# Layer-normalised causal attention plus top-four routed and shared experts, with residual

A Trainium2 kernel in raw Bass, and a series of changes to it. Each change is traced through the code, then its result is given.

The kernel runs six phases in turn: it prepares the weights, normalises and projects, routes, attends, runs the experts and combines. Each phase opens its own stack of buffers, and all but the last pass results on through DRAM scratch such as `q_d`, `y_d` and `att_d`, or through kept tensors such as `s.pos4`. Inside a phase each engine has its own instruction stream, mostly a `Fori` loop over pairs of chunks or tiles with double buffers chosen by `p`. Inside a phase, order between engines comes from semaphores: a producer increments one on completion, and a consumer waits for a count, mostly computed from the loop index. Routing turns the top-four choices into positions and slot offsets, the Pool engine scatters and gathers rows by them, and `combine` sums attention, shared and weighted routed results.

## The inputs

The reference program's inputs, by name, type and shape:

~~~text
L0_attn_x: float32 [4, 1024, 256]
L0_attn_Wq: float32 [256, 256]
L0_attn_bq: float32 [256]
L0_attn_Wk: float32 [256, 256]
L0_attn_bk: float32 [256]
L0_attn_Wv: float32 [256, 256]
L0_attn_bv: float32 [256]
L0_attn_Wo: float32 [256, 256]
L0_attn_bo: float32 [256]
L0_ffn_gate_w: float32 [16, 256]
L0_ffn_w_gate: float32 [16, 256, 176]
L0_ffn_w_up: float32 [16, 256, 176]
L0_ffn_w_down: float32 [16, 176, 256]
L0_ffn_sw_gate: float32 [256, 352]
L0_ffn_sw_up: float32 [256, 352]
L0_ffn_sw_down: float32 [352, 256]
~~~

## The kernel

This version passes the check below. Parts that the changes do not touch are left out, as marked.

~~~python
from contextlib import ExitStack
import concourse.bass as bass
from concourse import mybir
F32 = mybir.dt.float32
F16 = mybir.dt.float16
BF16 = mybir.dt.bfloat16
I32 = mybir.dt.int32
U32 = mybir.dt.uint32
ALU = mybir.AluOpType
ACT = mybir.ActivationFunctionType
AX = mybir.AxisListType
P = 128
XS = 64.0
WS = 256.0
HS = 8.0
PASSES = [(0, 0), (0, 1), (1, 0)]
Q_TERMS = [0, 0, 0, 1, 1, 2]
K_TERMS = [0, 1, 2, 0, 1, 0]
MASKED = -1e30
LN_EPS = 1e-5
def token_mixer_with_experts(nc, x, wq, bq, wk, bk, wv, bv, wo, bo,
                             gate_w, w_gate, w_up, w_down, sw_gate, sw_up, sw_down, out):
    B, N, D = x.shape
    T = B * N
    E, _, I = w_gate.shape
    SH = sw_gate.shape[1] // I
    EW = E + SH
    H, DK = 16, D // 16
    TOPK = 4
    HC = D // P
    IP = I // 2
    TT = T // P
    CH = 512
    NCH = T // CH
    TPC = CH // P
    HG = H // 4
    NG = B * HG
    KT = N // P
    QC = N // CH
    UT = T * TOPK // P + E
    RS = UT * P
    STK = len(Q_TERMS) * DK
    STM = STK + 3
# ... lines 44 to 46 left out
    xrow_d = nc.dram_tensor("xrow_d", (T, 2 * D), F16).ap()
    xcol_d = nc.dram_tensor("xcol_d", (TT, P, 4 * P), F16).ap()
    q_d = nc.dram_tensor("q_d", (3, D, T), BF16).ap()
    k_d = nc.dram_tensor("k_d", (3, D, T), BF16).ap()
    v_d = nc.dram_tensor("v_d", (T, H, 2 * DK), F32).ap()
    att_d = nc.dram_tensor("att_d", (T, D), F32).ap()
    shared_d = nc.dram_tensor("shared_d", (T, D), F32).ap()
    slot_d = nc.dram_tensor("slot_d", (RS, 1), I32).ap()
    y_d = nc.dram_tensor("y_d", (RS, D), F32).ap()
    keep = ExitStack()
    with keep:
        def alloc(ctx):
            def sb(name, shape, dt=F32):
                return ctx.enter_context(nc.sbuf_tensor(name, shape, dt))
            def ps(name, shape, dt=F32):
                return ctx.enter_context(nc.psum_tensor(name, shape, dt))
            def sem(name):
                return ctx.enter_context(nc.semaphore(name))
# ... lines 65 to 75 left out
        wk4 = sb("wk4", [P, TT, TOPK])
        pos4 = sb("pos4", [P, TT * TOPK], I32)
        tile_e = sb("tile_e", [1, UT], I32)
        weights_and_constants(nc, locals())
        normalise_and_project(nc, locals())
        route(nc, locals())
        attention(nc, locals())
        experts(nc, locals())
        combine(nc, locals())
def wait_apart(eng, sem, value, passed):
    eng.wait_ge(sem, value)
    eng.sem_inc(passed, 1)
class Shapes:
    def __init__(self, names):
        self.__dict__.update(names)
def weights_and_constants(nc, names):
    s = Shapes(names)
    D, E, EW, I, IP, HC, HG, DK = s.D, s.E, s.EW, s.I, s.IP, s.HC, s.HG, s.DK
    with ExitStack() as ctx:
        sb, ps, sem = s.alloc(ctx)
        NB = 3
# ... lines 97 to 115 left out
        def _(sp):
            for e in range(EW):
                n = e % NB
                if e >= NB:
                    sp.wait_ge(lo_made, 2 * (e - NB + 1))
                g, u, d = sources(e)
                sp.dma_start(gu[:, n, :, 0, :], g).then_inc(gu_in[n], 16)
                sp.dma_start(gu[:, n, :, 1, :], u).then_inc(gu_in[n], 16)
                sp.dma_start(dn[:, n], d).then_inc(gu_in[n], 16)
        @block.gpsimd
        def _(pool):
            pool.memset(s.woP[:, :, :], 0.0).then_inc(wo_clear, 1)
            for t in (s.ident16, s.identb, s.ident, s.maskq, s.maskk):
                last = pool.memset(t[:, :], 0.0)
            last.then_inc(const_set, 1)
            pool.wait_ge(const_set, 1)
            for t in (s.ident16, s.identb, s.ident):
                pool.affine_select(out=t[:, :], in_=t[:, :], compare_op=ALU.not_equal, fill=1.0, base=0,
                                   pattern=[[-1, P]], channel_multiplier=1)
            pool.affine_select(out=s.maskq[:, :], in_=s.maskq[:, :], compare_op=ALU.is_ge, fill=MASKED, base=0,
                               pattern=[[-1, P]], channel_multiplier=1)
            pool.affine_select(out=s.maskk[:, :], in_=s.maskk[:, :], compare_op=ALU.is_ge, fill=MASKED, base=0,
                               pattern=[[1, P]], channel_multiplier=-1).then_inc(const_made, 1)
            pool.wait_ge(wo_clear, 1)
            for hg in range(HG):
                for h in range(4):
                    r = (4 * hg + h) * DK
                    pool.dma_start(s.woP[32 * h:32 * h + DK, hg, :], s.wo[r:r + DK, :]).then_inc(wo_in, 16)
            pool.dma_start(s.woP[DK:DK + 1, 0, :], s.bo.rearrange("(a n) -> a n", a=1)).then_inc(wo_in, 16)
            pool.wait_ge(wo_in, 16 * (4 * HG + 1))
            pool.wait_ge(const_made, 1)
        @block.scalar
        def _(act):
            for e in range(EW):
                n = e % NB
                act.wait_ge(gu_in[n], 48 * (e // NB + 1))
                act.activation(s.gu_w[:, e, 0].rearrange("p c (a i) -> p c a i", a=2), gu[:, n], ACT.Copy,
                               scale=WS).then_inc(hi_made, 1)
                act.activation(s.dn_w[:, e, 0], dn[:, n], ACT.Copy, scale=WS).then_inc(hi_made, 1)
        @block.vector
        def _(dve):
            for e in range(EW):
                n = e % NB
                dve.wait_ge(hi_made, 2 * e + 1)
                dve.scalar_tensor_tensor(out=s.gu_w[:, e, 1].rearrange("p c (a i) -> p c a i", a=2), in0=gu[:, n],
                                         scalar=WS, in1=s.gu_w[:, e, 0].rearrange("p c (a i) -> p c a i", a=2),
                                         op0=ALU.mult, op1=ALU.subtract).then_inc(lo_made, 1)
                dve.wait_ge(hi_made, 2 * e + 2)
                dve.scalar_tensor_tensor(out=s.dn_w[:, e, 1], in0=dn[:, n], scalar=WS, in1=s.dn_w[:, e, 0],
                                         op0=ALU.mult, op1=ALU.subtract).then_inc(lo_made, 1)
def normalise_and_project(nc, names):
    s = Shapes(names)
    D, E, HC, H, DK, TT, TPC, CH, NCH = s.D, s.E, s.HC, s.H, s.DK, s.TT, s.TPC, s.CH, s.NCH
    MO = D // P
    with ExitStack() as ctx:
# ... lines 171 to 178 left out
        X = sb("X", [P, 2, TPC, D])
        XN = sb("XN", [P, 2, TPC, D])
        XR = sb("XR", [P, 2, TPC, 2, D], F16)
        XT = sb("XT", [P, 2, TPC, 2, HC, P], F16)
# ... lines 183 to 189 left out
        F = sb("F", [P, 4, CH])
        R1 = sb("R1", [P, 4, CH])
        F3 = sb("F3", [P, 4, 3, CH], BF16)
        V = sb("V", [P, TPC, H, 2 * DK])
        tp = [ps(f"tp{i}", [P, 2, 4 * P], F16) for i in range(2)]
        qk = [ps(f"qk{i}", [P, CH]) for i in range(2)]
        vp = [ps(f"vp{i}", [P, 2, D]) for i in range(2)]
        lg = ps("lg", [P, TPC, E])
        gt = ps("gt", [P, HC, E])
        sp_passed = sem("sp_passed"); dve_passed = sem("dve_passed")
        w_in = sem("w_in"); b_in = sem("b_in"); w_hi = sem("w_hi"); w_lo = sem("w_lo"); v_ones = sem("v_ones")
        gt_done = sem("gt_done"); gt_out = sem("gt_out")
        x_in = [sem("x_in0"), sem("x_in1")]
        stats = sem("stats"); aggr = sem("aggr"); ve_done = sem("ve_done"); rv_done = sem("rv_done"); rstd_done = sem("rstd_done")
        nw_done = sem("nw_done"); xn_done = sem("xn_done"); xhi = sem("xhi"); xlo = sem("xlo")
        turned = sem("turned"); xt_done = sem("xt_done")
        qk_done = sem("qk_done"); f_done = sem("f_done"); f1_done = sem("f1_done"); r1_done = sem("r1_done")
        f2_done = sem("f2_done"); f3_done = sem("f3_done"); v_done = sem("v_done"); v_out = sem("v_out")
        lg_done = sem("lg_done"); lg_out = sem("lg_out")
        xr_st = sem("xr_st"); xt_st = sem("xt_st"); qk_st = sem("qk_st"); v_st = sem("v_st")
        block = ctx.enter_context(nc.Block())
        def load_x(eng, p, src):
            eng.dma_start(X[:, p], src.rearrange("(j p) d -> p j d", p=P)).then_inc(x_in[p], 16)
        @block.sync
        def _(sp):
            for i, w in enumerate((s.wq, s.wk, s.wv)):
                sp.dma_start(w32[:, i], w.rearrange("(c p) n -> p c n", p=P)).then_inc(w_in, 16)
            sp.dma_start(g32[:, :], s.gate_w).then_inc(b_in, 16)
            for i, b in enumerate((s.bq, s.bk)):
                sp.dma_start(bqk[:, i, :], b.rearrange("(m p) -> p m", p=P),
                             allow_slow_non_contiguous=True).then_inc(b_in, 16)
            sp.dma_start(bvb[:, :], s.bv.rearrange("(a n) -> a n", a=1).broadcast_to([P, D])).then_inc(b_in, 16)
            with sp.Fori(0, NCH // 2) as cc:
                for p in range(2):
                    c = cc * 2 + p
                    t0 = c * CH
                    sp.wait_ge(xlo, TPC * (c + 1))
                    sp.dma_start(s.xrow_d[bass.ds(t0, CH), :].rearrange("(j p) d -> p j d", p=P),
                                 XR[:, p].rearrange("p j a d -> p j (a d)")).then_inc(xr_st, 16)
                    sp.wait_ge(xt_done, TPC * (c + 1))
                    sp.dma_start(s.xcol_d[bass.ds(c * TPC, TPC)].rearrange("j p f -> p j f"),
                                 XT[:, p].rearrange("p j a c t -> p j (a c t)")).then_inc(xt_st, 16)
                    for i, (src, dst) in enumerate(((0, s.q_d), (0, s.q_d), (1, s.k_d), (1, s.k_d))):
                        m = i % MO
                        wait_apart(sp, f3_done, 4 * c + i + 1, sp_passed)
                        sp.dma_start(dst[:, m * P:(m + 1) * P, bass.ds(t0, CH)].rearrange("a p t -> p a t"),
                                     F3[:, i]).then_inc(qk_st, 16)
                    wait_apart(sp, v_out, 2 * c + 2, sp_passed)
                    sp.dma_start(s.v_d[bass.ds(t0, CH)].rearrange("(j p) h e -> p j (h e)", p=P),
                                 V[:, :].rearrange("p j h e -> p j (h e)")).then_inc(v_st, 16)
            sp.wait_ge(xr_st, 16 * NCH)
            sp.wait_ge(xt_st, 16 * NCH)
            sp.wait_ge(qk_st, 64 * NCH)
            sp.wait_ge(v_st, 16 * NCH)
        @block.gpsimd
        def _(pool):
            load_x(pool, 0, s.xf[0:CH, :])
            load_x(pool, 1, s.xf[CH:2 * CH, :])
            pool.memset(V[:, :, :, DK:2 * DK], 1.0).then_inc(v_ones, 1)
            with pool.Fori(0, NCH // 2 - 1) as cc:
                for p in range(2):
                    c = cc * 2 + p
                    pool.wait_ge(xn_done, TPC * (c + 1))
                    load_x(pool, p, s.xf[bass.ds((c + 2) * CH, CH), :])
        @block.scalar
        def _(act):
            act.wait_ge(w_in, 48)
            for i in range(3):
                act.activation(w16[:, i, 0], w32[:, i], ACT.Copy, scale=WS).then_inc(w_hi, 1)
            act.wait_ge(gt_out, 1)
            act.activation(g16[:, 0], gT32[:, :, :], ACT.Copy, scale=WS).then_inc(w_hi, 1)
            act.wait_ge(b_in, 64)
            with act.Fori(0, NCH // 2) as cc:
                for p in range(2):
                    c = cc * 2 + p
                    act.wait_ge(rv_done, c + 1)
                    act.activation(rstd[:, p], rv[:, :], ACT.Sqrt, scale=XS * XS).then_inc(rstd_done, 1)
                    for j in range(TPC):
                        act.wait_ge(xn_done, TPC * c + j + 1)
# ... lines 269 to 279 left out
                    for i in range(4):
                        act.wait_ge(qk_done, 4 * c + i + 1)
                        if i == 0:
                            act.wait_ge(f3_done, 4 * c)
                        act.activation(F[:, i], qk[i % 2][:, :], ACT.Identity, scale=1.0 / (XS * WS),
                                       bias=bqk[:, i // 2, i % MO:i % MO + 1]).then_inc(f_done, 1)
# ... lines 286 to 291 left out
                    act.activation(s.logits[:, bass.ds(c * TPC, TPC), :], lg[:, :, :], ACT.Copy,
                                   scale=1.0 / (XS * WS)).then_inc(lg_out, 1)
        @block.vector
        def _(dve):
# ... lines 296 to 300 left out
            for i in range(3):
                dve.wait_ge(w_hi, i + 1)
                dve.scalar_tensor_tensor(out=w16[:, i, 1], in0=w32[:, i], scalar=WS, in1=w16[:, i, 0],
                                         op0=ALU.mult, op1=ALU.subtract).then_inc(w_lo, 1)
            dve.wait_ge(w_hi, 4)
            dve.scalar_tensor_tensor(out=g16[:, 1], in0=gT32[:, :, :], scalar=WS, in1=g16[:, 0],
                                     op0=ALU.mult, op1=ALU.subtract).then_inc(w_lo, 1)
            dve.wait_ge(b_in, 64)
            dve.wait_ge(v_ones, 1)
            with dve.Fori(0, NCH // 2) as cc:
                for p in range(2):
                    c = cc * 2 + p
                    dve.wait_ge(x_in[p], (cc + 1) * 16)
                    for j in range(TPC):
                        dve.bn_stats(st6[:, j], X[:, p, j]).then_inc(stats, 1)
                    for j in range(TPC):
                        wait_apart(dve, stats, TPC * c + j + 1, dve_passed)
                        dve.bn_aggr(mv[:, j], st6[:, j]).then_inc(aggr, 1)
                    dve.wait_ge(aggr, TPC * (c + 1))
                    dve.tensor_scalar(re_[:, :], mv[:, :, 1], LN_EPS, None, ALU.add).then_inc(ve_done, 1)
                    dve.wait_ge(ve_done, c + 1)
                    dve.reciprocal(rv[:, :], re_[:, :]).then_inc(rv_done, 1)
                    dve.wait_ge(rstd_done, c + 1)
                    newton(c, 0, dve.tensor_tensor(nw[:, 0], rstd[:, p], rstd[:, p], ALU.mult))
                    newton(c, 1, dve.tensor_tensor(nw[:, 1], nw[:, 0], re_[:, :], ALU.mult))
                    newton(c, 2, dve.tensor_scalar(nw[:, 2], nw[:, 1], -0.5 / (XS * XS), 1.5, ALU.mult, ALU.add))
                    newton(c, 3, dve.tensor_tensor(rfin[:, :], rstd[:, p], nw[:, 2], ALU.mult))
                    for j in range(TPC):
                        dve.tensor_scalar(XN[:, p, j], X[:, p, j], mv[:, j, 0:1], rfin[:, j:j + 1],
                                          ALU.subtract, ALU.mult).then_inc(xn_done, 1)
                    for j in range(TPC):
                        dve.wait_ge(xhi, TPC * c + j + 1)
                        dve.tensor_tensor(XR[:, p, j, 1], XN[:, p, j], XR[:, p, j, 0], ALU.subtract).then_inc(xlo, 1)
                    for i in range(4):
                        dve.wait_ge(f1_done, 4 * c + i + 1)
                        dve.tensor_tensor(R1[:, i], F[:, i], F3[:, i, 0], ALU.subtract).then_inc(r1_done, 1)
                        dve.wait_ge(f2_done, 4 * c + i + 1)
                        dve.tensor_tensor(F3[:, i, 2], R1[:, i], F3[:, i, 1], ALU.subtract).then_inc(f3_done, 1)
                    for i in range(2):
                        dve.wait_ge(v_done, 2 * c + i + 1)
                        if i == 0:
                            dve.wait_ge(v_st, 16 * c)
                        dve.scalar_tensor_tensor(
                            out=V[:, 2 * i:2 * i + 2, :, 0:DK],
                            in0=vp[i][:, :, :].rearrange("p j (h e) -> p j h e", h=H), scalar=1.0 / (XS * WS),
                            in1=bvb[:, :].rearrange("p (a h e) -> p a h e", a=1, h=H).broadcast_to([P, 2, H, DK]),
                            op0=ALU.mult, op1=ALU.add).then_inc(v_out, 1)
        @block.tensor
        def _(pe):
# ... lines 350 to 354 left out
            with pe.Fori(0, NCH // 2) as cc:
                for p in range(2):
# ... lines 357 to 375 left out
                    for i in range(4):
                        w, m = i // MO, i % MO
                        pe.wait_ge(f_done, 4 * c if i < 2 else 4 * c + i - 1)
                        n = 0
                        for a, b in PASSES:
# ... lines 381 to 385 left out
                    for i in range(2):
                        pe.wait_ge(v_out, 2 * c)
                        for j in range(2):
                            n = 0
# ... lines 390 to 395 left out
def route(nc, names):
    s = Shapes(names)
    TT, E, TOPK, UT, RS = s.TT, s.E, s.TOPK, s.UT, s.RS
    with ExitStack() as ctx:
# ... lines 400 to 443 left out
        def per_token(t):
            return t[:, :].rearrange("p (t a) -> p t a", a=1).broadcast_to([P, TT, E])
        @block.gpsimd
        def _(pool):
            pool.memset(zslot[:, :], 0).then_inc(c0, 1)
            pool.memset(ones[:, :], 1.0)
            pool.memset(zero[:, :], 0.0)
            pool.iota(iota_e[:, :], [[1, E]], base=0, channel_multiplier=0, allow_small_or_imprecise_dtypes=True)
            pool.iota(iota_u[:, :], [[1, UT]], base=0, channel_multiplier=0, allow_small_or_imprecise_dtypes=True)
            pool.iota(tok[:, :], [[P, TT]], base=0, channel_multiplier=1).then_inc(c0, 1)
            pool.wait_ge(c0, 2)
            pool.affine_select(out=tri[:, :], in_=ones[:, :], compare_op=ALU.is_gt, fill=0.0, base=0,
                               pattern=[[1, P]], channel_multiplier=-1).then_inc(const, 1)
            pool.dma_start(s.slot_d.rearrange("(p r) a -> p (r a)", p=P), zslot[:, :]).then_inc(zeroed, 16)
            pool.wait_ge(zeroed, 16)
            pool.wait_ge(routed, 1)
            for i in range(TT * TOPK):
                pool.indirect_dma_start(s.slot_d, bass.IndirectOffsetOnAxis(ap=slot_i[:, i:i + 1], axis=0),
                                        tok[:, i // TOPK:i // TOPK + 1], None).then_inc(scattered, 16)
            pool.wait_ge(scattered, 16 * TT * TOPK)
        @block.scalar
        def _(act):
            act.wait_ge(step, 2)
            act.activation(ex[:, :, :], sh[:, :, :], ACT.Exp).then_inc(expd, 1)
        @block.tensor
        def _(pe):
            pe.wait_ge(const, 1)
            pe.wait_ge(mm, 1)
            pe.matmul(rank_p[:, :, :], tri[:, :], chosen[:, :, :], start=True, stop=True).then_inc(mm, 1)
            pe.matmul(cnt_p[:, :, :], ones[:, :], chosen[:, :, :], start=True, stop=True).then_inc(mm, 1)
        @block.vector
        def _(dve):
            done = [0]
            def then(ins):
                done[0] += 1
                ins.then_inc(step, 1)
                dve.wait_ge(step, done[0])
# ... lines 481 to 496 left out
            then(dve.tensor_tensor(s.wk4[:, :, :], top8[:, :, 0:TOPK],
                                   trec[:, :].rearrange("p (t a) -> p t a", a=1).broadcast_to([P, TT, TOPK]), ALU.mult))
            for k in range(TOPK):
                then(dve.tensor_tensor(hot[:, k], idxf[:, :, k:k + 1].broadcast_to([P, TT, E]),
                                       iota_e[:, :].rearrange("p (a e) -> p a e", a=1).broadcast_to([P, TT, E]),
                                       ALU.is_equal))
            then(dve.tensor_tensor(m2[:, 0], hot[:, 0], hot[:, 1], ALU.add))
            then(dve.tensor_tensor(m2[:, 1], hot[:, 2], hot[:, 3], ALU.add))
            then(dve.tensor_tensor(chosen[:, :, :], m2[:, 0], m2[:, 1], ALU.add))
            dve.tensor_copy(m2[:, 0], chosen[:, :, :]).then_inc(mm, 1)
            dve.wait_ge(mm, 3)
            for e in range(E):
                last = dve.tensor_tensor_scan(csum[:, e], cnt_p[:, :, e], zero[:, :], 0.0, ALU.add, ALU.add)
            then(last)
            then(dve.tensor_tensor(exc[:, :, :], csum[:, :, :], cnt_p[:, :, :].rearrange("p t e -> p e t"), ALU.subtract))
            then(dve.tensor_scalar(total_i[:, :], csum[:, :, TT - 1], float(P - 1), None, ALU.add))
            then(dve.tensor_scalar(tiles_i[:, :], total_i[:, :], 7, None, ALU.arith_shift_right))
            then(dve.tensor_copy(tiles_f[:, :], tiles_i[:, :]))
            then(dve.tensor_tensor_scan(tend[:, :], tiles_f[:, :], zero[:, 0:E], 0.0, ALU.add, ALU.add))
            then(dve.tensor_tensor(base[:, :], tend[:, :], tiles_f[:, :], ALU.subtract))
            then(dve.tensor_scalar(base[:, :], base[:, :], float(P), None, ALU.mult))
            then(dve.tensor_tensor(place[:, :, :], rank_p[:, :, :], exc[:, :, :].rearrange("p e t -> p t e"), ALU.add))
            then(dve.tensor_tensor(place[:, :, :], place[:, :, :],
                                   base[:, :].rearrange("p (a e) -> p a e", a=1).broadcast_to([P, TT, E]), ALU.add))
            for k in range(TOPK):
                then(dve.tensor_tensor(pk[:, :, :], place[:, :, :], hot[:, k], ALU.mult))
                then(dve.tensor_reduce(posf[:, :, k], pk[:, :, :], AX.X, ALU.add))
            pf = posf[:, :, :].rearrange("p t k -> p (t k)")
            then(dve.tensor_copy(s.pos4[:, :], pf))
            then(dve.tensor_scalar(hi_i[:, :], s.pos4[:, :], 7, None, ALU.arith_shift_right))
            then(dve.tensor_copy(hi_f[:, :], hi_i[:, :]))
            then(dve.tensor_scalar(pt_f[:, :], pf, float(UT), None, ALU.mult))
            then(dve.scalar_tensor_tensor(out=slot_f[:, :], in0=hi_f[:, :], scalar=1.0 - P * UT, in1=pt_f[:, :],
                                          op0=ALU.mult, op1=ALU.add))
            then(dve.tensor_copy(slot_i[:, :], slot_f[:, :]))
            then(dve.tensor_tensor(cmp[:, :, 0:E - 1],
                                   iota_u[:, :].rearrange("p (u a) -> p u a", a=1).broadcast_to([1, UT, E - 1]),
                                   tend[0:1, 0:E - 1].rearrange("p (a e) -> p a e", a=1).broadcast_to([1, UT, E - 1]),
                                   ALU.is_ge))
            then(dve.tensor_reduce(te[:, :], cmp[:, :, 0:E - 1], AX.X, ALU.add))
            dve.tensor_copy(s.tile_e[:, :], te[:, :]).then_inc(routed, 1)
def attention(nc, names):
    s = Shapes(names)
    D, N, B, H, DK, HG, NG, KT, QC, CH, TT = s.D, s.N, s.B, s.H, s.DK, s.HG, s.NG, s.KT, s.QC, s.CH, s.TT
    STK, STM = s.STK, s.STM
    with ExitStack() as ctx:
# ... lines 543 to 546 left out
        PB = 3
# ... lines 548 to 554 left out
        OT = sb("OT", [P, HG, N])
        XA = sb("XA", [P, 2, D])
        YA = sb("YA", [P, 2, D])
# ... lines 558 to 563 left out
        PIECES = 38
# ... lines 565 to 588 left out
        MAXP, STEPS, SCP = max_pieces(), key_steps(), score_pieces()
        NST = len(STEPS)
# ... lines 591 to 600 left out
        def _(pool):
            for b in range(2):
                pool.memset(part[:, b, 1], -3.0e38)
            pool.memset(selr[:, :, :], 0.0)
            pool.memset(selb[:, :, :], 0.0).then_inc(a_const, 1)
            pool.wait_ge(a_const, 1)
            for c in range(KT):
                pool.affine_select(out=selr[:, c, 4 * c:4 * c + 4], in_=selr[:, c, 4 * c:4 * c + 4],
                                   compare_op=ALU.not_equal, fill=1.0, base=-DK, pattern=[[-32, 4]],
                                   channel_multiplier=1)
                last = pool.affine_select(out=selb[:, c, :].rearrange("p (h r) -> p h r", h=4),
                                          in_=selb[:, c, :].rearrange("p (h r) -> p h r", h=4),
                                          compare_op=ALU.not_equal, fill=1.0, base=-4 * c, pattern=[[-1, 4], [0, 32]],
                                          channel_multiplier=1)
            last.then_inc(a_sel, 1)
        @block.sync
        def _(sp):
            def load_group(b, hg, p):
                t0 = b * N
                for dst, src, terms in ((Ks, s.k_d, K_TERMS), (Qs, s.q_d, Q_TERMS)):
                    for n, a in enumerate(terms):
                        sp.dma_start(dst[n * DK:(n + 1) * DK, p],
                                     src[a, hg * 4 * DK:(hg + 1) * 4 * DK, bass.ds(t0, N)]
                                     .rearrange("(h r) t -> r h t", h=4)).then_inc(qk_in[p], 16)
                sp.dma_start(Vs[:, p].rearrange("p k h e -> p k (h e)"),
                             s.v_d[bass.ds(t0, N), 4 * hg:4 * hg + 4, :]
                             .rearrange("(k p) h e -> p k (h e)", p=P)).then_inc(v_in[p], 16)
            def send_max(g, p):
                sp.wait_ge(nm_done, g + 1)
                for a in range(3):
                    sp.dma_start(Qs[STK + a:STK + a + 1, p].rearrange("o h (t q) -> o (h t) q", q=P),
                                 nm[:, p, a, :]).then_inc(nm_in, 16)
            def batch(b, last):
                for hg in range(HG):
                    g = b * HG + hg
                    p = hg % 2
                    if not (last and hg == HG - 1):
                        sp.wait_ge(pv_done, NST * g)
                        load_group(b if hg < HG - 1 else b + 1, (hg + 1) % HG, 1 - p)
                        send_max(g + 1, 1 - p)
                for t in range(KT):
                    tt = b * KT + t
                    sp.wait_ge(ya_done, b * KT + t)
                    sp.dma_start(XA[:, t % 2], s.xf[bass.ds(tt * P, P), :]).then_inc(xa_in[t % 2], 16)
                    sp.wait_ge(ya_done, b * KT + t + 1)
                    sp.dma_start(s.att_d[bass.ds(tt * P, P), :], YA[:, t % 2]).then_inc(ya_st, 16)
            load_group(0, 0, 0)
            send_max(0, 0)
            with sp.Fori(0, B - 1) as b:
                batch(b, False)
            batch(B - 1, True)
            sp.wait_ge(ya_st, 16 * TT)
        @block.tensor
        def _(pe):
            def max_piece(g, p, r, n):
                t, k0, w, h0, nh = MAXP[n]
                bank = smp[n % 2]
                if n == 0:
                    pe.wait_ge(qk_in[p], 16 * 12 * (r + 1))
                pe.wait_ge(red_done, PIECES * g + n - 1 if n else PIECES * g)
                for i in range(nh):
                    h = h0 + i
# ... lines 663 to 760 left out
        def _(dve):
# ... lines 762 to 767 left out
            def close_max(g, p):
# ... lines 769 to 772 left out
                dve.wait_ge(mT_done, g + 1)
                dve.tensor_scalar(nm[:, p, 0], m, -1.0, None, ALU.mult).then_inc(nm_a, 1)
                dve.wait_ge(nm_a, 3 * g + 1)
                dve.scalar_tensor_tensor(out=nres[:, :], in0=m, scalar=-1.0, in1=nm[:, p, 0], op0=ALU.mult,
                                         op1=ALU.subtract).then_inc(nm_a, 1)
                dve.wait_ge(nm_a, 3 * g + 2)
                dve.tensor_copy(nm[:, p, 1], nres[:, :]).then_inc(nm_a, 1)
                dve.wait_ge(nm_a, 3 * g + 3)
                dve.tensor_tensor(nm[:, p, 2], nres[:, :], nm[:, p, 1], ALU.subtract).then_inc(nm_done, 1)
            def out_chunk(g, q):
                dve.wait_ge(pv_done, NST * g + (4 if q == 0 else NST))
                if q == 0:
                    dve.wait_ge(ot_done, QC * g)
                dve.tensor_copy(oe[:, q], pvp[:, :]).then_inc(oe_done, 1)
            def finish_group(g, hg):
                dve.wait_ge(sum_done, g + 1)
                dve.reciprocal(rc[:, :], misc[0:4 * KT, 0:P]).then_inc(rc_done, 1)
                for q in range(QC):
                    dve.wait_ge(rb_done, QC * g + q + 1)
                    dve.tensor_tensor(OT[:, hg, q * CH:(q + 1) * CH], misc[:, :], oe[:, q],
                                      ALU.mult).then_inc(ot_done, 1)
            def project(b):
                for t in range(KT):
# ... lines 796 to 799 left out
                    else:
                        dve.wait_ge(ya_st, 16 * (b * KT))
                    dve.tensor_tensor(YA[:, t % 2], misc[:, 0:D], XA[:, t % 2], ALU.add).then_inc(ya_done, 1)
            def batch(b, last):
                for hg in range(HG):
# ... lines 805 to 827 left out
        def _(act):
            def exps(g, n):
                st, h0, nh = SCP[n]
                w = CH - STEPS[st][2]
                act.wait_ge(st_done, PIECES * g + n + 1)
                if h0 == 0:
                    if st >= PB:
                        act.wait_ge(pv_done, NST * g + st - PB + 1)
                    else:
                        act.wait_ge(pv_done, NST * g)
                act.activation(probs[:, st % PB, h0 * w:(h0 + nh) * w], stp[n % 2][:, 0:nh * w], ACT.Exp,
                               scale=float(DK) ** -0.5).then_inc(exp_done, 1)
            with act.Fori(0, NG) as g:
                for n in range(PIECES):
                    exps(g, n)
def experts(nc, names):
    s = Shapes(names)
    D, E, SH, I, IP, HC, TT, UT, RS = s.D, s.E, s.SH, s.I, s.IP, s.HC, s.TT, s.UT, s.RS
    with ExitStack() as ctx:
# ... lines 847 to 849 left out
        XG = sb("XG", [P, 2, 2, HC, P], F16)
        XC = sb("XC", [P, 2, 2, HC, P], F16)
        th = sb("th", [IP, 2, 2, P])
        sg = sb("sg", [IP, 2, 2, P])
        hf = sb("hf", [IP, 2, 2, P])
        h16 = sb("h16", [IP, 2, 2, 2, P], F16)
        Y = sb("Y", [P, 2, D])
        xp = ps("xp", [P, 4 * P], F16)
        gup = [ps(f"gup{i}", [P, 4 * P]) for i in range(2)]
        yp = [ps(f"yp{i}", [P, D]) for i in range(2)]
        pool_passed = sem("pool_passed")
        sl_in = sem("sl_in"); idx_done = sem("idx_done"); xg_in = [sem("xg_in0"), sem("xg_in1")]
        xc_in = [sem("xc_in0"), sem("xc_in1")]
        xp_done = sem("xp_done"); xc_done = sem("xc_done"); gu_done = sem("gu_done"); th_done = sem("th_done")
        sg_done = sem("sg_done"); hf_done = sem("hf_done"); hh_done = sem("hh_done"); hl_done = sem("hl_done")
        y_done = sem("y_done"); yo_done = sem("yo_done"); y_st = sem("y_st")
        block = ctx.enter_context(nc.Block())
        NU = UT + TT * SH
        def expert(t, e, *ix):
            if isinstance(e, int):
# ... lines 870 to 889 left out
        def act_unit(act, v, p):
            act.wait_ge(gu_done, v + 1)
            act.wait_ge(sg_done, v)
            act.activation(th[:, p].rearrange("i c t -> i (c t)"), gup[p][0:IP, 0:2 * P], ACT.Tanh,
                           scale=0.5 / (XS * WS)).then_inc(th_done, 1)
            act.wait_ge(hf_done, v + 1)
            act.activation(h16[:, p, 0], hf[:, p], ACT.Copy).then_inc(hh_done, 1)
        def dve_unit(dve, v, p):
            dve.wait_ge(th_done, v + 1)
            dve.scalar_tensor_tensor(out=sg[:, p].rearrange("i c t -> i (c t)"),
                                     in0=th[:, p].rearrange("i c t -> i (c t)"), scalar=1.0,
                                     in1=gup[p][0:IP, 0:2 * P], op0=ALU.add, op1=ALU.mult).then_inc(sg_done, 1)
            dve.wait_ge(sg_done, v + 1)
            dve.wait_ge(hh_done, v)
            dve.scalar_tensor_tensor(out=hf[:, p].rearrange("i c t -> i (c t)"),
                                     in0=sg[:, p].rearrange("i c t -> i (c t)"),
                                     scalar=0.5 * HS / (XS * WS) ** 2, in1=gup[p][0:IP, 2 * P:4 * P],
                                     op0=ALU.mult, op1=ALU.mult).then_inc(hf_done, 1)
            dve.wait_ge(hh_done, v + 1)
            dve.tensor_tensor(h16[:, p, 1], hf[:, p], h16[:, p, 0], ALU.subtract).then_inc(hl_done, 1)
        @block.gpsimd
        def _(pool):
            pool.dma_start(slots[:, :], s.slot_d.rearrange("(p u) a -> p (u a)", p=P)).then_inc(sl_in, 16)
            pool.wait_ge(sl_in, 16)
            with pool.Fori(0, UT // 2) as uu:
                for p in range(2):
                    u = uu * 2 + p
                    pool.wait_ge(xp_done, uu * 2)
                    pool.tensor_copy(idx[:, p:p + 1], slots[:, bass.ds(u, 1)]).then_inc(idx_done, 1)
                    wait_apart(pool, idx_done, u + 1, pool_passed)
                    pool.indirect_dma_start(XG[:, p].rearrange("p a c t -> p (a c t)"), None, s.xrow_d,
                                            bass.IndirectOffsetOnAxis(ap=idx[:, p:p + 1], axis=0)).then_inc(xg_in[p], 16)
        @block.sync
        def _(sp):
            with sp.Fori(0, UT // 2) as uu:
                for p in range(2):
                    u = uu * 2 + p
                    sp.wait_ge(yo_done, u + 1)
                    sp.dma_start(s.y_d[bass.ds(u * P, P), :], Y[:, p]).then_inc(y_st, 16)
            with sp.Fori(0, TT // 2) as tt:
                for p in range(2):
                    t = tt * 2 + p
                    sp.wait_ge(gu_done, UT + tt * 4)
                    sp.dma_start(XC[:, p].rearrange("p a c t -> p (a c t)"),
                                 s.xcol_d[bass.ds(t, 1)].rearrange("o p f -> p (o f)")).then_inc(xc_in[p], 16)
                    sp.wait_ge(yo_done, UT + t + 1)
                    sp.dma_start(s.shared_d[bass.ds(t * P, P), :], Y[:, p]).then_inc(y_st, 16)
            sp.wait_ge(y_st, 16 * (UT + TT))
        @block.tensor
        def _(pe):
            with pe.Fori(0, UT // 2) as uu:
                for p in range(2):
                    u = uu * 2 + p
                    e = pe.value_load(s.tile_e[0:1, bass.ds(u, 1)], min_val=0, max_val=E - 1)
                    pe.wait_ge(xg_in[p], 16 * (uu + 1))
                    pe.wait_ge(xc_done, u)
                    for a in range(2):
                        for h in range(HC):
                            o = (a * HC + h) * P
                            last = pe.transpose(xp[:, o:o + P], XG[:, p, a, h], s.ident16[:, :])
                    last.then_inc(xp_done, 1)
                    pe.wait_ge(xc_done, u + 1)
                    pe.wait_ge(sg_done, uu * 2)
                    pe.wait_ge(hf_done, uu * 2)
                    gate_up(pe, p, p, e)
                    pe.wait_ge(hl_done, u + 1)
                    pe.wait_ge(yo_done, uu * 2)
                    down(pe, p, p, e, True, True)
            with pe.Fori(0, TT // 2) as tt:
                for p in range(2):
                    t = tt * 2 + p
                    pe.wait_ge(xc_in[p], 16 * (tt + 1))
                    for i in range(SH):
                        v = UT + t * SH + i
                        pe.wait_ge(hf_done, v)
                        gate_up(pe, p, i, E + i)
                        pe.wait_ge(hl_done, v + 1)
                        if i == 0:
                            pe.wait_ge(yo_done, UT + t)
                        down(pe, i, p, E + i, i == 0, i == SH - 1)
        @block.scalar
        def _(act):
            with act.Fori(0, UT // 2) as uu:
                for p in range(2):
                    u = uu * 2 + p
                    act.wait_ge(xp_done, u + 1)
                    act.wait_ge(gu_done, uu * 2)
                    act.activation(XC[:, p].rearrange("p a c t -> p (a c t)"), xp[:, :], ACT.Copy).then_inc(xc_done, 1)
                    act.wait_ge(y_done, uu * 2)
                    act_unit(act, u, p)
                    act.wait_ge(y_done, u + 1)
                    act.wait_ge(y_st, uu * 32)
                    act.activation(Y[:, p], yp[p][:, :], ACT.Copy, scale=1.0 / (HS * WS)).then_inc(yo_done, 1)
            with act.Fori(0, TT // 2) as tt:
                for p in range(2):
                    t = tt * 2 + p
                    for i in range(SH):
                        act.wait_ge(y_done, UT + t * SH)
                        act_unit(act, UT + t * SH + i, i)
                    act.wait_ge(y_done, UT + (t + 1) * SH)
                    act.wait_ge(y_st, 16 * UT + tt * 32)
                    act.activation(Y[:, p], yp[p][:, :], ACT.Copy, scale=1.0 / (HS * WS)).then_inc(yo_done, 1)
        @block.vector
        def _(dve):
            with dve.Fori(0, UT // 2) as uu:
                for p in range(2):
                    dve_unit(dve, uu * 2 + p, p)
            with dve.Fori(0, TT) as t:
                for i in range(SH):
                    dve_unit(dve, UT + t * SH + i, i)
def combine(nc, names):
    s = Shapes(names)
    D, TT, TOPK = s.D, s.TT, s.TOPK
    with ExitStack() as ctx:
        sb, ps, sem = s.alloc(ctx)
        NBUF = 2
        R = sb("R", [P, NBUF, TOPK, D])
        A = sb("A", [P, NBUF, 2, D])
        O = sb("O", [P, NBUF, D])
        ix = sb("ix", [P, NBUF, TOPK], I32)
        r_in = [sem("r_in0"), sem("r_in1")]; a_in = [sem("a_in0"), sem("a_in1")]
        acc = sem("acc"); o_done = sem("o_done"); o_st = sem("o_st"); ix_done = sem("ix_done"); pool_passed = sem("c_passed")
        block = ctx.enter_context(nc.Block())
        @block.gpsimd
        def _(pool):
            with pool.Fori(0, TT // 2) as tt:
                for p in range(2):
                    t = tt * 2 + p
                    pool.wait_ge(o_done, tt * 2)
                    pool.tensor_copy(ix[:, p], s.pos4[:, bass.ds(t * TOPK, TOPK)]).then_inc(ix_done, 1)
                    wait_apart(pool, ix_done, t + 1, pool_passed)
                    for k in range(TOPK):
                        pool.indirect_dma_start(R[:, p, k], None, s.y_d,
                                                bass.IndirectOffsetOnAxis(ap=ix[:, p, k:k + 1], axis=0)).then_inc(r_in[p], 16)
        @block.sync
        def _(sp):
            with sp.Fori(0, TT // 2) as tt:
                for p in range(2):
                    t = tt * 2 + p
                    sp.wait_ge(o_done, tt * 2)
                    sp.dma_start(A[:, p, 0], s.att_d[bass.ds(t * P, P), :]).then_inc(a_in[p], 16)
                    sp.dma_start(A[:, p, 1], s.shared_d[bass.ds(t * P, P), :]).then_inc(a_in[p], 16)
                    sp.wait_ge(o_done, t + 1)
                    sp.dma_start(s.outf[bass.ds(t * P, P), :], O[:, p]).then_inc(o_st, 16)
            sp.wait_ge(o_st, 16 * TT)
        @block.vector
        def _(dve):
            with dve.Fori(0, TT // 2) as tt:
                for p in range(2):
                    t = tt * 2 + p
                    dve.wait_ge(a_in[p], 32 * (tt + 1))
                    dve.wait_ge(o_st, 32 * tt)
                    dve.tensor_tensor(O[:, p], A[:, p, 0], A[:, p, 1], ALU.add).then_inc(acc, 1)
                    dve.wait_ge(r_in[p], 64 * (tt + 1))
                    for k in range(TOPK):
                        dve.wait_ge(acc, 4 * t + k + 1)
                        ins = dve.scalar_tensor_tensor(out=O[:, p], in0=R[:, p, k],
                                                       scalar=s.wk4[:, bass.ds(t, 1), k].rearrange("p o -> p o"),
                                                       in1=O[:, p], op0=ALU.mult, op1=ALU.add)
                        ins.then_inc(acc if k < TOPK - 1 else o_done, 1)
_INS = ["L0_attn_x", "L0_attn_Wq", "L0_attn_bq", "L0_attn_Wk", "L0_attn_bk", "L0_attn_Wv", "L0_attn_bv",
        "L0_attn_Wo", "L0_attn_bo", "L0_ffn_gate_w", "L0_ffn_w_gate", "L0_ffn_w_up", "L0_ffn_w_down",
        "L0_ffn_sw_gate", "L0_ffn_sw_up", "L0_ffn_sw_down"]
def kernel(**inputs):
# ... lines 1054 to 1059 left out
    for name in _INS:
        a = _np.ascontiguousarray(inputs[name])
        arrays[name] = a
        args.append(nc.dram_tensor(name, a.shape, _mybir.dt.from_np(a.dtype), kind="ExternalInput").ap())
    shape = tuple(inputs["L0_attn_x"].shape)
    args.append(nc.dram_tensor("out_0", shape, _mybir.dt.from_np(_np.dtype("float32")), kind="ExternalOutput").ap())
# ... lines 1066 to 1069 left out
~~~

## The check

Each version is built for the chip and then run in the instruction-level simulator with its race detector on. The run must end, and the outputs must be finite and agree with the reference within bounds. A version can fail by a data race (a PSUM bank conflict among them), a semaphore race, a deadlock, NaN or inf, wrong values, a read of memory that it has not written, or a refusal by the build. The simulator fills memory that was never written with NaN and refuses most reads of bytes that still belong to an earlier tile.

## Change 1, to the kernel above

~~~diff
--- before.py
+++ after.py
@@ -231,10 +231,10 @@
                                  XT[:, p].rearrange("p j a c t -> p j (a c t)")).then_inc(xt_st, 16)
                     for i, (src, dst) in enumerate(((0, s.q_d), (0, s.q_d), (1, s.k_d), (1, s.k_d))):
                         m = i % MO
-                        wait_apart(sp, f3_done, 4 * c + i + 1, sp_passed)
+                        sp.wait_ge(f3_done, 4 * c + i + 1)
                         sp.dma_start(dst[:, m * P:(m + 1) * P, bass.ds(t0, CH)].rearrange("a p t -> p a t"),
                                      F3[:, i]).then_inc(qk_st, 16)
-                    wait_apart(sp, v_out, 2 * c + 2, sp_passed)
+                    sp.wait_ge(v_out, 2 * c + 2)
                     sp.dma_start(s.v_d[bass.ds(t0, CH)].rearrange("(j p) h e -> p j (h e)", p=P),
                                  V[:, :].rearrange("p j h e -> p j (h e)")).then_inc(v_st, 16)
             sp.wait_ge(xr_st, 16 * NCH)
@@ -314,7 +314,7 @@
                     for j in range(TPC):
                         dve.bn_stats(st6[:, j], X[:, p, j]).then_inc(stats, 1)
                     for j in range(TPC):
-                        wait_apart(dve, stats, TPC * c + j + 1, dve_passed)
+                        dve.wait_ge(stats, TPC * c + j + 1)
                         dve.bn_aggr(mv[:, j], st6[:, j]).then_inc(aggr, 1)
                     dve.wait_ge(aggr, TPC * (c + 1))
                     dve.tensor_scalar(re_[:, :], mv[:, :, 1], LN_EPS, None, ALU.add).then_inc(ve_done, 1)
~~~

The change replaces the three `wait_apart` calls in `normalise_and_project` with plain `wait_ge` on the same semaphores and values, leaving `sp_passed` and `dve_passed` allocated but never incremented there. Two things are to be checked: whether the stores of `F3[:, i]` and `V` start only after the writes counted by `f3_done` and `v_out`, and whether `bn_aggr` reads `st6[:, j]` only after its `bn_stats` completes.

For each `i` the Vector engine waits for `f1_done` and `f2_done` at `4 * c + i + 1`, reads `F3[:, i, 0]` and `F3[:, i, 1]`, and writes `F3[:, i, 2]` with `.then_inc(f3_done, 1)`. Four such increments per chunk make `4 * c + i + 1` the count at which this `i` is complete in all three parts. `V` takes two writes per chunk, rows 0 to 1 and rows 2 to 3, each adding one to `v_out`. The ones half was set by the Pool memset, which `dve.wait_ge(v_ones, 1)` orders before the loop. At `2 * c + 2` the whole of `V` is written, and the sequencer issues the store only then. The overwrite in chunk `c + 1` waits for `v_st` at `16 * (c + 1)`.

`stats` gains four per chunk, one per `bn_stats`, and the Vector queue is strict FIFO. When `stats` reaches `TPC * c + j + 1`, the write of `st6[:, j]` in this chunk has completed, so `bn_aggr` reads finished data. `dve.wait_ge(aggr, TPC * (c + 1))` then holds back the next chunk's overwrite.

Verdict: it passes the check.

Result: the version passed the check.

## Change 2, to the kernel above

~~~diff
--- before.py
+++ after.py
@@ -916,7 +916,7 @@
                     u = uu * 2 + p
                     pool.wait_ge(xp_done, uu * 2)
                     pool.tensor_copy(idx[:, p:p + 1], slots[:, bass.ds(u, 1)]).then_inc(idx_done, 1)
-                    wait_apart(pool, idx_done, u + 1, pool_passed)
+                    pool.wait_ge(idx_done, u + 1)
                     pool.indirect_dma_start(XG[:, p].rearrange("p a c t -> p (a c t)"), None, s.xrow_d,
                                             bass.IndirectOffsetOnAxis(ap=idx[:, p:p + 1], axis=0)).then_inc(xg_in[p], 16)
         @block.sync
~~~

The change makes the Pool engine's wait on `idx_done` in `experts` a plain `wait_ge`, so that `pool_passed` is allocated there but no longer incremented. Two things are to be checked: whether the gather into `XG[:, p]` reads `idx[:, p:p + 1]` only after the `tensor_copy` that writes it has completed, and whether no engine's progress depends on the value of `pool_passed`.

For each unit `u` the Pool engine issues one `tensor_copy` into `idx[:, p:p + 1]` with `.then_inc(idx_done, 1)`, and then `pool.wait_ge(idx_done, u + 1)`. Before that copy the counter can stand at no more than `u`, so the wait passes only on this copy's own increment. The Trainium skill, page "GPSIMD Engine Reference", states that an instruction completes when all eight cores have landed their writes, and that a wait on that completion orders a later Pool instruction. The gather into `XG[:, p]` therefore reads all 128 offsets of unit `u`.

The copy overwrites the slot that unit `u - 2` used. It stands behind `pool.wait_ge(xp_done, uu * 2)`, and the Tensor engine raised `xp_done` for that unit only after its `xg_in[p]` wait, so the earlier gather had landed.

`wait_apart` waits on its `sem` argument and adds one to `passed`. What the Tensor engine needs from this loop is `xg_in[p]` at `16 * (uu + 1)`, and the gather still adds 16 to it. Leaving `pool_passed` at zero holds back nothing.

Verdict: it passes the check.

Result: the version passed the check.

## Change 3, to the kernel above

~~~diff
--- before.py
+++ after.py
@@ -503,6 +503,7 @@
             then(dve.tensor_tensor(m2[:, 0], hot[:, 0], hot[:, 1], ALU.add))
             then(dve.tensor_tensor(m2[:, 1], hot[:, 2], hot[:, 3], ALU.add))
             then(dve.tensor_tensor(chosen[:, :, :], m2[:, 0], m2[:, 1], ALU.add))
+            dve.engine_nop() if False else None
             dve.tensor_copy(m2[:, 0], chosen[:, :, :]).then_inc(mm, 1)
             dve.wait_ge(mm, 3)
             for e in range(E):
@@ -521,14 +522,7 @@
             for k in range(TOPK):
                 then(dve.tensor_tensor(pk[:, :, :], place[:, :, :], hot[:, k], ALU.mult))
                 then(dve.tensor_reduce(posf[:, :, k], pk[:, :, :], AX.X, ALU.add))
-            pf = posf[:, :, :].rearrange("p t k -> p (t k)")
-            then(dve.tensor_copy(s.pos4[:, :], pf))
-            then(dve.tensor_scalar(hi_i[:, :], s.pos4[:, :], 7, None, ALU.arith_shift_right))
-            then(dve.tensor_copy(hi_f[:, :], hi_i[:, :]))
-            then(dve.tensor_scalar(pt_f[:, :], pf, float(UT), None, ALU.mult))
-            then(dve.scalar_tensor_tensor(out=slot_f[:, :], in0=hi_f[:, :], scalar=1.0 - P * UT, in1=pt_f[:, :],
-                                          op0=ALU.mult, op1=ALU.add))
-            then(dve.tensor_copy(slot_i[:, :], slot_f[:, :]))
+            then(dve.tensor_copy(s.pos4[:, :].rearrange("p (t k) -> p t k", k=TOPK), posf[:, :, :]))
             then(dve.tensor_tensor(cmp[:, :, 0:E - 1],
                                    iota_u[:, :].rearrange("p (u a) -> p u a", a=1).broadcast_to([1, UT, E - 1]),
                                    tend[0:1, 0:E - 1].rearrange("p (a e) -> p a e", a=1).broadcast_to([1, UT, E - 1]),
~~~

The change adds a conditional expression that emits no instruction and replaces the steps in `route` from `pf` through `slot_i` with one copy of `posf` into a rearranged view of `s.pos4`. Two things are to be checked: whether `s.pos4` receives each position in the order that `combine` reads, and whether `slot_i` holds the slot offsets before the scatter into `s.slot_d` reads it.

`posf` has the order `p t k` and is filled through `posf[:, :, k]`. The view `s.pos4[:, :].rearrange("p (t k) -> p t k", k=TOPK)` places entry `(t, k)` in column `4 * t + k`. `combine` copies `s.pos4[:, bass.ds(t * TOPK, TOPK)]`, columns `4 * t` to `4 * t + 3`, so the positions arrive in the order it expects.

The offsets for the scatter came from `then(dve.tensor_copy(slot_i[:, :], slot_f[:, :]))`, which the diff deletes. Between the reductions into `posf` and `.then_inc(routed, 1)` the Vector engine now writes `s.pos4`, `cmp`, `te` and `s.tile_e`. The Pool engine passes `pool.wait_ge(routed, 1)`, and its first `indirect_dma_start` takes `slot_i[:, 0:1]` as row offsets.

No offset has been put there. `route` opens its buffers after `normalise_and_project` has closed its own, so the bytes under `slot_i` may still belong to a buffer of that earlier phase. The simulator refuses the read at this first scatter. A chip would be harmed too, since whatever bytes were left there would serve as row numbers into `s.slot_d`.

Verdict: it reads memory that it has not written, or goes out of bounds.

Result: the version read memory that it had not written, or went out of bounds.

~~~text
RuntimeError: Attempt to read data for sbuf tensor slot_i (id: 74) accessed memory that's potentially conflicting with
  - XR (line 60, 
~~~
